# A change to a kernel

A Trainium2 kernel in raw Bass. Each change is traced through the code before it is run; then its result is given, and at the end why.

## The inputs

From the reference program:

~~~python
kernel_name = 'mk_prb_d1_jaxref_r4_515a58'
~~~

The reference program's inputs, by name, type and shape:

~~~text
L0_attn_hidden_states: float32 [1, 2048, 512]
L0_attn_w_qkv: float32 [1536, 512]
L0_attn_w_o: float32 [512, 512]
L0_ffn_gate_W_packed: int32 [4096, 256]
L0_ffn_gate_scales: float32 [4096, 16]
L0_ffn_up_W_packed: int32 [4096, 256]
L0_ffn_up_scales: float32 [4096, 16]
L0_ffn_down_W_packed: int32 [512, 2048]
L0_ffn_down_scales: float32 [512, 128]
~~~

## The kernel

This version passes the check below. Parts that the changes do not touch are left out, as marked.

~~~python
import numpy as np
import concourse.bass as bass
from concourse import mybir
from contextlib import ExitStack
F32 = mybir.dt.float32
F32R = mybir.dt.float32r
BF16 = mybir.dt.bfloat16
F16 = mybir.dt.float16
I32 = mybir.dt.int32
ALU = mybir.AluOpType
ACT = mybir.ActivationFunctionType
AX = mybir.AxisListType
P = 128
S = 2048
H = 512
NH = 16
D = H // NH
MLP = 4096
KT = H // P
TT = S // P
W = 512
TC = S // W
# ... lines 23 to 30 left out
def norm_and_project(nc, x, wqkv_t, qk_scratch, v_scratch, xn_lo_scratch, xn_hi, xn_lo):
    LOADS = 4
    PER = TT // LOADS
    UNITS_QK = 2 * KT * TC
    UNITS = UNITS_QK + TT
    SLOTS = 4
    with ExitStack() as ctx:
        def sb(name, shape, dt):
            return ctx.enter_context(nc.sbuf_tensor(name, shape, dt))
        def sem(name):
            return ctx.enter_context(nc.semaphore(name))
# ... lines 42 to 56 left out
        x_loaded = [sem(f"x_loaded{i}") for i in range(LOADS)]
# ... lines 58 to 69 left out
        projected = sem("projected")
        hi_made = sem("hi_made")
        lo_made = sem("lo_made")
        stored = [sem(f"stored{i}") for i in range(SLOTS)]
        stored_v = [sem(f"stored_v{i}") for i in range(2)]
        block = ctx.enter_context(nc.Block())
        @block.sync
        def _(sp):
            for i in range(LOADS):
                sp.dma_start(x_sb[:, i * PER:(i + 1) * PER, :],
                             x[i * PER * P:(i + 1) * PER * P, :].rearrange("(t p) h -> p t h", p=P)
                             ).then_inc(x_loaded[i], 16)
                if i < 3:
                    sp.dma_start(w_sb[:, :, i * H:(i + 1) * H],
                                 wqkv_t[:, i * H:(i + 1) * H].rearrange("(k p) o -> p k o", p=P)
                                 ).then_inc(w_loaded[i], 16)
            sp.wait_ge(xn_lo_made, TT)
            sp.dma_start(xn_lo_scratch, xn_lo[:, :, :].bitcast(F32)).then_inc(xn_lo_stored, 16)
            for u in range(UNITS):
                sp.wait_ge(hi_made, u + 1)
                sp.wait_ge(lo_made, u + 1)
                if u < UNITS_QK:
                    ot, tc = divmod(u, TC)
                    rows = slice((ot % KT) * P, (ot % KT + 1) * P)
                    for part, tile in ((0, out_hi), (1, out_lo)):
                        sp.dma_start(qk_scratch[ot // KT, part, rows, tc * W:(tc + 1) * W],
                                     tile[:, u % SLOTS, :].bitcast(F32)).then_inc(stored[u % SLOTS], 16)
                else:
                    tt = u - UNITS_QK
                    sp.dma_start(v_scratch[tt * P:(tt + 1) * P, :, :],
                                 out_v[:, tt % 2, :, :, :].rearrange("p h a d -> p h (a d)").bitcast(F32)
                                 ).then_inc(stored_v[tt % 2], 16)
            sp.wait_ge(xn_lo_stored, 16)
            for s in range(SLOTS):
                sp.wait_ge(stored[s], 32 * (UNITS_QK // SLOTS))
            for s in range(2):
                sp.wait_ge(stored_v[s], 16 * (TT // 2))
        @block.gpsimd
        def _(pool):
            nc.gpsimd.memset(ident[:, :], 0.0).then_inc(ident_made, 1)
            pool.wait_ge(ident_made, 1)
            nc.gpsimd.affine_select(out=ident[:, :], in_=ident[:, :], compare_op=ALU.not_equal, fill=1.0,
                                    base=0, pattern=[[-1, P]], channel_multiplier=1).then_inc(ident_made, 1)
        @block.scalar
        def _(act):
            for i in range(LOADS):
                act.wait_ge(stats_made, (2 * PER + 1) * (i + 1))
                cols = slice(i * PER, (i + 1) * PER)
                nc.scalar.activation(std[:, cols], var_eps[:, cols], ACT.Sqrt).then_inc(std_made, 1)
            for i in range(3):
                act.wait_ge(w_loaded[i], 16)
                nc.scalar.activation(w_hi[:, :, i * H:(i + 1) * H], w_sb[:, :, i * H:(i + 1) * H],
                                     ACT.Copy).then_inc(w_hi_made, 1)
            for tt in range(TT):
                act.wait_ge(transposed, tt + 1)
                nc.scalar.activation(xn_hi[:, :, tt * P:(tt + 1) * P],
                                     pt[:, tt % 2, :].rearrange("p (k t) -> p k t", k=KT),
                                     ACT.Copy).then_inc(xn_hi_made, 1)
            for u in range(UNITS):
                act.wait_ge(projected, u + 1)
                if u < UNITS_QK:
                    if u >= SLOTS:
                        act.wait_ge(stored[u % SLOTS], 32 * (u // SLOTS))
                    nc.scalar.activation(out_hi[:, u % SLOTS, :], pj[:, u % SLOTS, :],
                                         ACT.Copy).then_inc(hi_made, 1)
                else:
                    tt = u - UNITS_QK
                    if tt >= 2:
                        act.wait_ge(stored_v[tt % 2], 16 * (tt // 2))
                    nc.scalar.activation(out_v[:, tt % 2, :, 0, :],
                                         pj[:, u % SLOTS, :].rearrange("p (h d) -> p h d", h=NH),
                                         ACT.Copy).then_inc(hi_made, 1)
        @block.vector
        def _(dve):
            n = 0
            for i in range(LOADS):
                dve.wait_ge(x_loaded[i], 16)
# ... lines 147 to 155 left out
                cols = slice(i * PER, (i + 1) * PER)
                nc.vector.tensor_scalar(var_eps[:, cols], mean_var[:, cols, 1], EPS, None,
                                        ALU.add).then_inc(stats_made, 1)
                n += 1
                dve.wait_ge(std_made, i + 1)
                nc.vector.reciprocal(rstd[:, cols], std[:, cols]).then_inc(rstd_made, 1)
                dve.wait_ge(rstd_made, i + 1)
                for tt in range(i * PER, (i + 1) * PER):
                    nc.vector.tensor_scalar(x_sb[:, tt, :], x_sb[:, tt, :], mean_var[:, tt, 0:1],
                                            rstd[:, tt:tt + 1], ALU.subtract, ALU.mult).then_inc(xn_made, 1)
            for tt in range(TT):
                dve.wait_ge(xn_hi_made, tt + 1)
                cols = slice(tt * P, (tt + 1) * P)
                nc.vector.tensor_tensor(xn_lo[:, :, cols], pt[:, tt % 2, :].rearrange("p (k t) -> p k t", k=KT),
                                        xn_hi[:, :, cols].bitcast(F32), ALU.subtract).then_inc(xn_lo_made, 1)
                if tt % 4 == 3 and tt // 4 < 3:
                    i = tt // 4
                    dve.wait_ge(w_hi_made, i + 1)
                    cols = slice(i * H, (i + 1) * H)
                    nc.vector.tensor_tensor(w_lo[:, :, cols], w_sb[:, :, cols], w_hi[:, :, cols].bitcast(F32),
                                            ALU.subtract).then_inc(w_lo_made, 1)
            for u in range(UNITS):
# ... lines 178 to 181 left out
                else:
                    tt = u - UNITS_QK
                    nc.vector.tensor_tensor(out_v[:, tt % 2, :, 1, :],
                                            pj[:, u % SLOTS, :].rearrange("p (h d) -> p h d", h=NH),
                                            out_v[:, tt % 2, :, 0, :].bitcast(F32), ALU.subtract).then_inc(lo_made, 1)
        @block.tensor
        def _(pe):
            pe.wait_ge(ident_made, 2)
            for tt in range(TT):
# ... lines 191 to 193 left out
                for kt in range(KT):
                    par, half = divmod(kt, 2)
                    first = 2 * P * half + par
                    last = nc.tensor.transpose(pt[:, tt % 2, kt * P:(kt + 1) * P],
                                               x_sb[:, tt, first:first + 2 * P - 1:2], ident[:, :])
                last.then_inc(transposed, 1)
            pe.wait_ge(xn_lo_made, TT)
            for u in range(UNITS):
                if u % (KT * TC) == 0:
                    pe.wait_ge(w_lo_made, u // (KT * TC) + 1)
                if u >= SLOTS:
                    pe.wait_ge(lo_made, u - SLOTS + 1)
                for kt in range(KT):
                    if u < UNITS_QK:
                        ot, tc = divmod(u, TC)
                        o, t = slice(ot * P, (ot + 1) * P), slice(tc * W, (tc + 1) * W)
                        last = mm3(nc, pj[:, u % SLOTS, :], w_hi[:, kt, o], w_lo[:, kt, o],
                                   xn_hi[:, kt, t], xn_lo[:, kt, t], kt == 0, kt == KT - 1)
                    else:
                        tt = u - UNITS_QK
                        o, t = slice(2 * H, 3 * H), slice(tt * P, (tt + 1) * P)
# ... lines 215 to 221 stand in the diff
    CAP = W
    QK_BUFS = GROUP
    V_BUFS = 2
# ... lines 225 to 230 left out
    STEPS = [(qc, pair, 0 if pair < 2 * qc + 1 else W // 2) for qc in range(TC) for pair in range(2 * qc + 2)]
    NS = len(STEPS)
    WHOLE = {8, 13, 17}
    POOL_HI = set(range(NS))
    POOL_LO = {3, 6, 11, 16}
    LAST = [s for s in range(NS) if s + 1 == NS or STEPS[s + 1][0] != STEPS[s][0]]
    CHAIN = 3 * NS // 4
    BESIDE = {s: [] for s in range(NS)}
    for u in range(NU):
        ahead, s = divmod(CHAIN + u * NS // NU, NS)
# ... lines 241 to 246 stand in the diff
        return (h + whole) * parts.count(who) + parts[:part + 1].count(who) + CREDIT
    with ExitStack() as ctx:
        def sb(name, shape, dt):
            return ctx.enter_context(nc.sbuf_tensor(name, shape, dt))
        def sem(name):
            return ctx.enter_context(nc.semaphore(name))
        q_stack = [sb(f"q_stack{i}", [P, S], F32R) for i in range(QK_BUFS)]
        k_stack = [sb(f"k_stack{i}", [P, S], F32R) for i in range(QK_BUFS)]
        v_stack = [sb(f"v_stack{i}", [P, TT, VW], F32R) for i in range(V_BUFS)]
        e_sb = sb("e_sb", [P, E_BUFS, 2, W], F32)
# ... lines 257 to 262 stand in the diff
        rest2 = sb("rest2", [P, TT], F32)
        max_cols = sb("max_cols", [P, TT, P], BF16)
        ident = sb("ident_bf", [P, P], BF16)
        mask_q = sb("mask_q", [P, P], BF16)
        mask_k = sb("mask_k", [P, 2 * P], BF16)
        p_st = ctx.enter_context(nc.psum_tensor("p_st", [P, 2, 2, W], F32))
        p_s = ctx.enter_context(nc.psum_tensor("p_s", [P, 2, W], F32))
        p_o = ctx.enter_context(nc.psum_tensor("p_o", [P, 2, W], F32))
# ... lines 271 to 282 left out
        exp_done = sem("exp_done")
        hi_made = {who: sem(f"e_hi_made_{who}") for who in ("act", "pool")}
        lo_made = {who: sem(f"e_lo_made_{who}") for who in ("dve", "pool")}
# ... lines 286 to 291 stand in the diff
        def load_qk(sp, h, par):
            rows = bass.ds(h * D, D)
            for strip, part in enumerate((0, 0, 1)):
                sp.dma_start(q_stack[par][strip * D:(strip + 1) * D, :].bitcast(F32),
                             qk_scratch[0, part, rows, :]).then_inc(qk_loaded[par], 16)
# ... lines 297 to 302 stand in the diff
                             v_scratch[:, bass.ds(2 * h + part, 1), :].rearrange("(t p) a d -> p t (a d)", p=P)
                             ).then_inc(v_loaded[par], 16)
        @block.sync
        def _(sp):
            load_qk(sp, 0, 0)
# ... lines 308 to 313 stand in the diff
                    sp.wait_ge(pv_done, h * NS + E_BUFS)
                    if not (last and j + 1 >= GROUP):
                        load_v(sp, h + 1, (j + 1) % V_BUFS)
                    if not (last and j + QK_BUFS - 1 >= GROUP):
                        load_qk(sp, h + QK_BUFS - 1, (j + QK_BUFS - 1) % QK_BUFS)
                    for qc in range(TC):
# ... lines 320 to 332 stand in the diff
                return None
            return g * GROUP + j + dj, (j + dj) % GROUP, s
        def make_hi(eng, h, s):
            who, n, w = HI[s], h * NS + s, W - STEPS[s][2]
# ... lines 337 to 341 left out
            else:
                eng.sem_inc(pool_turns, 1)
                nc.gpsimd.tensor_scalar(e_hi[:, s % E_BUFS, :, 0:w], e_sb[:, s % E_BUFS, :, 0:w], 1.0, 1.0, ALU.mult,
                                        ALU.mult).then_inc(hi_made["pool"], 1)
        def make_lo(eng, h, s):
            who, w = LO[s], W - STEPS[s][2]
            eng.wait_ge(hi_made[HI[s]], made(HI, HI[s], h, s))
            eng.wait_ge(pv_done, h * NS + s + 1)
# ... lines 350 to 352 left out
        @block.gpsimd
        def _(pool):
# ... lines 355 to 376 left out
            def group(g, last):
                for j in range(GROUP):
                    for s in range(NS):
# ... lines 380 to 387 left out
            with pool.Fori(0, NH // GROUP - 1) as g:
                group(g, False)
            group(NH // GROUP - 1, True)
        @block.scalar
        def _(act):
# ... lines 393 to 396 left out
            def exps(h, s):
                qc, pair, q0 = STEPS[s]
                w = W - q0
                act.wait_ge(st_ready, h * NS + s + 1)
                before = s - E_BUFS
                if before % NS in WHOLE:
                    act.wait_ge(pv_done, h * NS + s + 1)
# ... lines 404 to 407 left out
            def lower_part(h, s):
                qc = STEPS[s][0]
                act.wait_ge(pv_done, h * NS + s + 1 + E_BUFS)
                act.wait_ge(sums_out[qc % 2], (h * 2 + qc // 2 + 1) * 16)
# ... lines 412 to 421 left out
            def group(g, last):
                for j in range(GROUP):
                    h = g * GROUP + j
                    final = last and j == GROUP - 1
                    for s in range(NS):
# ... lines 427 to 430 left out
                        if s >= NS - TC and not final:
                            max_row(h + 1, (j + 1) % QK_BUFS, s - (NS - TC))
                        if s - 1 in LAST:
                            lower_part(h, s - 1)
                    lower_part(h, NS - 1)
            with act.Fori(0, NH // GROUP - 1) as g:
                group(g, False)
            group(NH // GROUP - 1, True)
        @block.vector
        def _(dve):
            for k in k_stack:
                nc.vector.memset(k[ROWS:P, :].bitcast(F32), 0.0).then_inc(minus_one, 1)
            for v in v_stack:
                nc.vector.memset(v[:, :, D:2 * D].bitcast(F32), 0.0).then_inc(minus_one, 1)
            dve.wait_ge(minus_one, QK_BUFS + V_BUFS)
            for k in k_stack:
                nc.vector.memset(k[ROWS:ROWS + 3, :].bitcast(F32), -1.0).then_inc(minus_one, 1)
            for v in v_stack:
                nc.vector.memset(v[:, :, D:D + 1].bitcast(F32), 1.0).then_inc(minus_one, 1)
            dve.wait_ge(consts, NC)
            dve.sem_inc(lo_made["dve"], CREDIT)
            dve.sem_inc(o_free, 2)
# ... lines 453 to 457 left out
            def split_max(h, first=False):
                dve.wait_ge(maxed, (h + 1) * NU + 2)
                if not first:
# ... lines 461 to 474 left out
            def add_parts(g, h, j, qc):
                dve.wait_ge(lo_sum_made, h * TC + qc + 1)
                nc.vector.tensor_tensor(attn_t[j * D:(j + 1) * D, bass.ds(g * S + qc * W, W)],
                                        p_o[2 * D:VW, qc % 2, :], lo_sum[0:D, qc % 2, :],
                                        ALU.add).then_inc(o_free, 1)
            for u in range(NU):
                unit_max(0, u)
            split_max(0, first=True)
            for s in range(CHAIN, NS):
                for heads, u in BESIDE[s]:
                    unit_max(heads - 1, u)
# ... lines 486 to 495 stand in the diff
                            make_lo(dve, at[0], at[2])
                        for heads, u in BESIDE[s]:
                            if not (last and j + heads >= GROUP):
                                unit_max(h + heads, u)
# ... lines 500 to 505 stand in the diff
        @block.tensor
        def _(pe):
# ... lines 508 to 510 left out
            def scores(h, par, u):
# ... lines 512 to 514 left out
                last = nc.tensor.matmul(p_s[:, u % 2, 0:w], q_stack[par][0:ROWS, i * P:(i + 1) * P],
                                        k_stack[par][0:ROWS, k:k + w], start=True, stop=not diagonal)
# ... lines 517 to 520 left out
            def turn_max(h, r):
                if r == 0:
                    pe.wait_ge(max_split, h + 1)
                    pe.wait_ge(o_free, h * TC + 1)
# ... lines 525 to 529 left out
            def scores_t(h, par, s):
                qc, pair, q0 = STEPS[s]
                w = W - q0
                if pair == 0:
                    pe.wait_ge(max_rows, h * TC + qc + 2)
                pe.wait_ge(exp_done, h * NS + s + 1)
                for t in range(2):
                    kt = 2 * pair + t
                    diagonal = kt * P >= qc * W
                    last = nc.tensor.matmul(p_st[:, s % 2, t, 0:w], k_stack[par][:, kt * P:(kt + 1) * P],
                                            q_stack[par][:, qc * W + q0:(qc + 1) * W], start=True,
# ... lines 541 to 545 left out
            def product_v(h, par, s):
                qc, pair, q0 = STEPS[s]
                w = W - q0
                if pair == 0:
                    pe.wait_ge(o_free, h * TC + qc + 1)
                if s == 0:
                    pe.wait_ge(max_rows, (h + 1) * TC + 1)
                final_step = s in LAST
                if s in WHOLE:
                    pe.wait_ge(exp_done, h * NS + s + 3)
                    for t in range(2):
                        last = nc.tensor.matmul(p_o[0:VW, qc % 2, q0:], v_stack[par][:, 2 * pair + t, :].bitcast(F32),
# ... lines 558 to 562 left out
                for part, tile in ((0, e_hi), (1, e_lo)):
                    if part:
                        pe.wait_ge(lo_made[LO[s]], made(LO, LO[s], h, s))
                    for t in range(2):
                        last = nc.tensor.matmul(p_o[0:VW, qc % 2, q0:], v_stack[par][:, 2 * pair + t, :],
# ... lines 568 to 580 left out
            for s in range(CHAIN, NS):
# ... lines 582 to 585 left out
            def group(g, last):
                for j in range(GROUP):
                    h = g * GROUP + j
                    pe.wait_ge(v_loaded[j % V_BUFS], (g * (GROUP // V_BUFS) + j // V_BUFS + 1) * 32)
                    for s in range(NS):
                        if (at := ahead(g, j, s, LEAD, last)) is not None:
                            scores_t(*at)
                        for heads, u in BESIDE[s]:
                            if last and j + heads >= GROUP:
# ... lines 595 to 599 left out
                        if s >= NS - TC and not (last and j + 1 >= GROUP):
                            turn_max(h + 1, s - (NS - TC))
                        product_v(h, j % V_BUFS, s)
# ... lines 603 to 675 stand in the diff
    ROUND = PAIR * TC
    NB = 8
    REP = P // NB
# ... lines 679 to 681 left out
    with ExitStack() as ctx:
        acc = acc[:, :].rearrange("p (k t) -> p k t", k=KT)
        def sb(name, shape, dt):
# ... lines 685 to 692 stand in the diff
        weight = sb("weight", [P, 2, W], F32)
        w_hi = [sb(f"w_hi{i}", [P, 3, 2, W], F32R) for i in range(2)]
        w_lo = [sb(f"w_lo{i}", [P, 3, 2, W], F32R) for i in range(2)]
        gate = sb("gate", [P, 2, W], F32)
        poly = sb("poly", [P, 2, W], F32)
        inter = sb("inter", [P, 2, W], F32)
        i_hi = sb("i_hi", [P, 2, 2, W], F32R)
        i_lo = sb("i_lo", [P, 2, 2, W], F32R)
# ... lines 701 to 706 stand in the diff
        weight_lo = sem("weight_lo")
        gate_done = sem("gate_done")
        up_done = sem("up_done")
# ... lines 710 to 718 left out
        added = sem("added")
        out_stored = sem("out_stored")
        block = ctx.enter_context(nc.Block())
        def load_chunk(sp, c, par):
            cols = bass.ds(c * CN, CN)
            for m, pk in enumerate((gate_p, up_p)):
                sp.dma_start(packed[par][:, m, :].rearrange("p (k n) -> p k n", k=2),
                             pk[:, cols].rearrange("(k p) n -> p k n", p=P)).then_inc(loaded[par], 16)
# ... lines 727 to 740 stand in the diff
                    c = PAIR * i + half
                    if not last:
                        sp.wait_ge(weight_lo, 3 * (c + 1))
                        load_chunk(sp, c + 2, half)
            with sp.Fori(0, CHUNKS // PAIR - 1) as i:
                round_(i, False)
            for tc in range(TC):
                sp.wait_ge(added, (CHUNKS - 1) * TC + tc + 2)
                sp.dma_start(out_t[:, tc * W:(tc + 1) * W].rearrange("(k p) t -> p k t", p=P),
                             acc[:, :, tc * W:(tc + 1) * W]).then_inc(out_stored, 16)
            sp.wait_ge(out_stored, 16 * TC)
# ... lines 752 to 759 left out
        @block.scalar
        def _(act):
            def hi_weights(c, par, m, first=False):
                act.wait_ge(unpacked, 7 * (3 * c + m + 1))
                if not first:
                    act.wait_ge(*((up_done, (c - 1) * TC + 1) if m < 2 else (down_done, (c - 1) * TC + 2)))
                nc.scalar.activation(w_hi[par][:, m, :, :], weight[:, :, :], ACT.Copy,
                                     scale=CODE_SCALE).then_inc(weight_hi, 1)
            def elementwise(n, buf):
                act.wait_ge(gate_done, n + 1)
                act.wait_ge(gelu_done, n + 1)
                nc.scalar.activation(gate[:, :, :], p_gate[:, :, :], ACT.Copy).then_inc(gate_out, 1)
                nc.scalar.activation(poly[:, :, :], p_gate[:, :, :], ACT.Square).then_inc(gate_out, 1)
                act.wait_ge(poly_done, 2 * n + 2)
                act.wait_ge(i_lo_done, n + 1)
                nc.scalar.activation(inter[:, :, :], poly[:, :, :], ACT.Tanh, scale=GELU_B).then_inc(tanh_done, 1)
                act.wait_ge(inter_done, n + 2)
                act.wait_ge(down_done, n + 1)
                nc.scalar.activation(i_hi[:, buf, :, :], inter[:, :, :], ACT.Copy).then_inc(i_hi_done, 1)
            def body(i, j, final, no_weights):
                if not no_weights:
                    c, par, _ = next_chunk(i, j)
                    hi_weights(c, par, j % TC)
                if not final:
                    elementwise(ROUND * i + j + 1, (j + 1) % 2)
# ... lines 785 to 790 stand in the diff
        def _(pool):
            def elementwise(n):
                pool.wait_ge(gate_out, 2 * n + 4)
                pool.sem_inc(pool_turns, 1)
                nc.gpsimd.tensor_scalar(poly[:, :, :], poly[:, :, :], GELU_A, 1.0, ALU.mult,
                                        ALU.add).then_inc(poly_done, 1)
                pool.wait_ge(poly_done, 2 * n + 1)
                nc.gpsimd.tensor_tensor(poly[:, :, :], poly[:, :, :], gate[:, :, :], ALU.mult).then_inc(poly_done, 1)
            def body(i, j, final, no_weights):
                if not final:
                    elementwise(ROUND * i + j + 1)
            elementwise(0)
            steps(pool, body)
        @block.vector
        def _(dve):
            def unpack(c, par, m, loads, first=False):
                k = 3 * c + m
                pk = packed[par][:, m, :]
                def own(step):
                    dve.wait_ge(unpacked, 7 * k + step)
                dve.wait_ge(loaded[par], LOADED * loads)
                if not (first and m == 0):
                    own(0)
                    dve.wait_ge(weight_lo, k)
                nc.vector.tensor_scalar(high[:, :], pk, 0xF0, 12, ALU.bitwise_and,
                                        ALU.logical_shift_left).then_inc(unpacked, 1)
                nc.vector.tensor_scalar(pair[:, :], pk, 0x0F, None, ALU.bitwise_and).then_inc(unpacked, 1)
                own(2)
                nc.vector.tensor_tensor(pair[:, :], pair[:, :], high[:, :], ALU.bitwise_or).then_inc(unpacked, 1)
                own(3)
                nc.vector.tensor_scalar(magnitude[:, :], pair[:, :], 0x00070007, 9, ALU.bitwise_and,
                                        ALU.logical_shift_left).then_inc(unpacked, 1)
                nc.vector.tensor_scalar(high[:, :], pair[:, :], 0x00080008, 12, ALU.bitwise_and,
                                        ALU.logical_shift_left).then_inc(unpacked, 1)
                own(5)
                nc.vector.tensor_tensor(magnitude[:, :], magnitude[:, :], high[:, :],
# ... lines 827 to 833 stand in the diff
                nc.vector.scalar_tensor_tensor(w_lo[par][:, m, :, :], weight[:, :, :], CODE_SCALE,
                                               w_hi[par][:, m, :, :].bitcast(F32), ALU.mult,
                                               ALU.subtract).then_inc(weight_lo, 1)
            def elementwise(n, buf):
                dve.wait_ge(tanh_done, n + 1)
                nc.vector.scalar_tensor_tensor(inter[:, :, :], inter[:, :, :], 1.0, gate[:, :, :],
                                               ALU.add, ALU.mult).then_inc(gelu_done, 1)
                dve.wait_ge(gelu_done, n + 2)
                dve.wait_ge(up_done, n + 2)
                nc.vector.scalar_tensor_tensor(inter[:, :, :], inter[:, :, :], 0.5, p_up[:, :, :],
                                               ALU.mult, ALU.mult).then_inc(inter_done, 1)
                dve.wait_ge(i_hi_done, n + 1)
                nc.vector.tensor_tensor(i_lo[:, buf, :, :], inter[:, :, :], i_hi[:, buf, :, :].bitcast(F32),
                                        ALU.subtract).then_inc(i_lo_done, 1)
            def body(i, j, final, no_weights):
                n = ROUND * i + j
                if not no_weights:
                    c, par, loads = next_chunk(i, j)
                    unpack(c, par, j % TC, loads)
                    lo_weights(c, par, j % TC)
# ... lines 854 to 856 left out
                here = acc[:, :, (j % TC) * W:(j % TC + 1) * W]
                nc.vector.tensor_tensor(here, here, p_out[:, :, :], ALU.add).then_inc(added, 1)
            dve.sem_inc(gelu_done, 1)
# ... lines 860 to 868 stand in the diff
        def _(pe):
            def gate_and_up(i, j, n):
                par = j // TC % 2
                tokens = slice((j % TC) * W, (j % TC + 1) * W)
                for m, bank, free, done in ((0, p_gate, gate_out, gate_done), (1, p_up, inter_done, up_done)):
# ... lines 874 to 876 left out
                    for nt in range(2):
                        for kt in range(KT):
                            rows = slice((kt % 2) * CN + nt * P, (kt % 2) * CN + (nt + 1) * P)
                            last = mm3(nc, bank[:, nt, :], w_hi[par][:, m, kt // 2, rows],
                                       w_lo[par][:, m, kt // 2, rows], xn_hi[:, kt, tokens], xn_lo[:, kt, tokens],
                                       kt == 0, kt == KT - 1)
                    last.then_inc(done, 1)
            def down(i, j, n):
# ... lines 885 to 888 left out
                pe.wait_ge(added, n + 1)
                for ot in range(KT):
                    for nt in range(2):
                        last = mm3(nc, p_out[:, ot, :], w_hi[par][:, 2, nt, ot * P:(ot + 1) * P],
                                   w_lo[par][:, 2, nt, ot * P:(ot + 1) * P], i_hi[:, j % 2, nt, :],
                                   i_lo[:, j % 2, nt, :], nt == 0, nt == 1)
                last.then_inc(down_done, 1)
            def body(i, j, final, no_weights):
                n = ROUND * i + j
                if not final:
                    ni, nj = (i + 1, 0) if j == ROUND - 1 else (i, j + 1)
                    gate_and_up(ni, nj, n + 1)
# ... lines 901 to 922 stand in the diff
    from concourse import mybir as _mybir
    from concourse.bass_utils import run_bass_kernel_spmd as _run
    a = {k[3:]: _np.asarray(v) for k, v in inputs.items()}
    x = a["attn_hidden_states"].reshape(S, H)
    def by_tiles(w):
        return w.reshape(MLP // (2 * P), P, 2, -1).transpose(3, 0, 2, 1).reshape(w.shape[1], MLP)
    laid = {
        "x": x,
        "x_t": x.T,
        "wqkv_t": a["attn_w_qkv"].T.reshape(H // 2, 2, 3 * H).transpose(1, 0, 2).reshape(H, 3 * H),
        "wo_t": a["attn_w_o"].T,
        "gate_p": by_tiles(a["ffn_gate_W_packed"]),
        "up_p": by_tiles(a["ffn_up_W_packed"]),
        "gate_up_s": _np.stack([by_tiles(a["ffn_gate_scales"]), by_tiles(a["ffn_up_scales"])])
        .reshape(2, 2, H // 64, MLP),
        "down_p": a["ffn_down_W_packed"].T,
        "down_s": a["ffn_down_scales"].T,
# ... lines 940 to 942 left out
    for name, v in laid.items():
        v = _np.ascontiguousarray(v)
        arrays[f"in_{name}"] = v
        args.append(nc.dram_tensor(f"in_{name}", v.shape, _mybir.dt.from_np(v.dtype), kind="ExternalInput").ap())
    args.append(nc.dram_tensor("out_t", (H, S), _mybir.dt.float32, kind="ExternalOutput").ap())
    layer(nc, *args)
    r = _run(nc, [arrays], core_ids=[0])
    return _np.ascontiguousarray(r.results[0]["out_t"].T).reshape(1, S, H)
~~~

## The check

Each version is built for the chip and then run in the instruction-level simulator with its race detector on. The run must end, and the outputs must be finite and agree with the reference within bounds. A version can fail by a data race, a semaphore race, a deadlock, NaN or inf, wrong values, a read of memory that it has not written, or a refusal by the build. The simulator fills memory that was never written with NaN and refuses most reads of bytes that still belong to an earlier tile.

## Change 1, to the kernel above

~~~diff
--- before.py
+++ after.py
@@ -215,7 +215,7 @@
                         last = mm3(nc, pj[:, u % SLOTS, :], xn_hi[:, kt, t], xn_lo[:, kt, t],
                                    w_hi[:, kt, o], w_lo[:, kt, o], kt == 0, kt == KT - 1)
                 last.then_inc(projected, 1)
-def attention(nc, qk_scratch, v_scratch, sum_scratch, attn_t):
+def attention(nc, qk_scratch, v_scratch, sum_scratch, wo_t, wo_sb, attn_t):
     GROUP = 4
     ROWS = 3 * D
     VW = 3 * D
@@ -241,6 +241,12 @@
         BESIDE[s].append((2 - ahead, u))
     HI = [None if s in WHOLE else "pool" if s in POOL_HI else "act" for s in range(NS)]
     LO = [None if s in WHOLE else "pool" if s in POOL_LO else "dve" for s in range(NS)]
+    NORMALISE = [[] for s in range(NS)]
+    for n in range((NH // GROUP - 1) * TC):
+        NORMALISE[2 + n].append((n // TC, n % TC))
+    for qc in range(TC - 1):
+        NORMALISE[LAST[qc] + 4].append((NH // GROUP - 1, qc))
+    ORDER = [piece for pieces in NORMALISE for piece in pieces] + [(NH // GROUP - 1, TC - 1)]
     CREDIT = 4
     def made(parts, who, h, s):
         whole, part = divmod(s, NS)
@@ -257,6 +263,7 @@
         e_hi = sb("e_hi", [P, E_BUFS, 2, W], F32R)
         e_lo = sb("e_lo", [P, E_BUFS, 2, W], F32R)
         lo_sum = sb("lo_sum", [D + 1, 2, W], F32)
+        recip = sb("recip", [P, W], F32)
         max_part = sb("max_part", [P, TT, TC], F32)
         row_max = sb("row_max", [P, TT], F32)
         rest1 = sb("rest1", [P, TT], F32)
@@ -286,6 +293,11 @@
         pv_done = sem("pv_done")
         lo_sum_made = sem("lo_sum_made")
         o_free = sem("o_free")
+        rows_loaded = [sem(f"rows_loaded{g}") for g in range(NH // GROUP - 1)]
+        last_rows = sem("last_rows")
+        inverted = sem("inverted")
+        normalised = sem("normalised")
+        wo_loaded = sem("wo_loaded")
         sums_out = [sem(f"sums_out{i}") for i in range(2)]
         block = ctx.enter_context(nc.Block())
         NC = 6
@@ -297,6 +309,10 @@
             for strip, part in enumerate((0, 1, 0)):
                 sp.dma_start(k_stack[par][strip * D:(strip + 1) * D, :].bitcast(F32),
                              qk_scratch[1, part, rows, :]).then_inc(qk_loaded[par], 16)
+        sum_rows = [t[:, :].bitcast(F32) for t in (q_stack[0], k_stack[0], q_stack[1], k_stack[1])]
+        def load_sums(sp, h, loaded, cols=slice(0, S)):
+            sp.dma_start(sum_rows[h // GROUP][h % GROUP * D:(h % GROUP + 1) * D, cols],
+                         sum_scratch[h, cols].partition_broadcast(D)).then_inc(loaded, 16)
         def load_v(sp, h, par):
             for part, col in ((0, 2 * D), (1, 0)):
                 sp.dma_start(v_stack[par][:, :, col:col + D].bitcast(F32),
@@ -308,6 +324,21 @@
             load_v(sp, 0, 0)
             for h in range(1, QK_BUFS - 1):
                 load_qk(sp, h, h)
+            sp.dma_start(wo_sb[:, :, :], wo_t.rearrange("(k p) o -> p k o", p=P)).then_inc(wo_loaded, 16)
+            def sums_of_earlier_heads(h):
+                for sums in sums_out:
+                    sp.wait_ge(sums, 16 * (TC // 2 * h + 1))
+                j = h % GROUP
+                if j == 1:
+                    for e in range(2 * GROUP):
+                        load_sums(sp, e, rows_loaded[e // GROUP])
+                elif j == 2:
+                    for e in range(2 * GROUP, 3 * GROUP):
+                        load_sums(sp, e, rows_loaded[2])
+                    for e in range(3 * GROUP, h):
+                        load_sums(sp, e, last_rows)
+                elif j == 3:
+                    load_sums(sp, h - 1, last_rows)
             def group(g, last):
                 for j in range(GROUP):
                     h = g * GROUP + j
@@ -320,13 +351,17 @@
                         sp.wait_ge(lo_sum_made, h * TC + qc + 1)
                         sp.dma_start(sum_scratch[bass.ds(h, 1), qc * W:(qc + 1) * W],
                                      lo_sum[D:D + 1, qc % 2, :]).then_inc(sums_out[qc % 2], 16)
+                        if last and qc == 0 and j > 0:
+                            sums_of_earlier_heads(h)
+                        if last and j == GROUP - 1:
+                            sp.wait_ge(sums_out[qc % 2], 16 * (h * (TC // 2) + qc // 2 + 2))
+                            load_sums(sp, h, last_rows, slice(qc * W, (qc + 1) * W))
             sp.sem_inc(sums_out[0], 16)
             sp.sem_inc(sums_out[1], 16)
             with sp.Fori(0, NH // GROUP - 1) as g:
                 group(g, False)
             group(NH // GROUP - 1, True)
-            for s in sums_out:
-                sp.wait_ge(s, 16 * (NH * TC // 2 + 1))
+            sp.wait_ge(wo_loaded, 16)
         def ahead(g, j, s, steps, last):
             dj, s = divmod(s + steps, NS)
             if last and j + dj >= GROUP:
@@ -486,10 +521,27 @@
             for s in range(LO_LEAD):
                 if LO[s] == "dve":
                     make_lo(dve, 0, s)
+            def normalise(g, qc):
+                cols = slice(qc * W, (qc + 1) * W)
+                if g < NH // GROUP - 1:
+                    dve.wait_ge(rows_loaded[g], 16 * GROUP)
+                else:
+                    dve.wait_ge(last_rows, 16 * (GROUP + qc))
+                    dve.wait_ge(o_free, (NH - 1) * TC + qc + 3)
+                n = ORDER.index((g, qc))
+                if n:
+                    dve.wait_ge(normalised, n)
+                nc.vector.reciprocal(recip[:, :], sum_rows[g][:, cols]).then_inc(inverted, 1)
+                dve.wait_ge(inverted, n + 1)
+                chunk = attn_t[:, g * S + qc * W:g * S + (qc + 1) * W]
+                nc.vector.tensor_tensor(chunk, chunk, recip[:, :], ALU.mult).then_inc(normalised, 1)
             def group(g, last):
                 for j in range(GROUP):
                     h = g * GROUP + j
                     for s in range(NS):
+                        if last and j == GROUP - 1:
+                            for piece in NORMALISE[s]:
+                                normalise(*piece)
                         if s == CHAIN and not (last and j + 1 >= GROUP):
                             split_max(h + 1)
                         if (at := ahead(g, j, s, LO_LEAD, last)) is not None and LO[at[2]] == "dve":
@@ -500,6 +552,8 @@
                         if s - 1 in LAST:
                             add_parts(g, h, j, STEPS[s - 1][0])
                     add_parts(g, h, j, TC - 1)
+                if last:
+                    normalise(g, TC - 1)
             with dve.Fori(0, NH // GROUP - 1) as g:
                 group(g, False)
             group(NH // GROUP - 1, True)
@@ -603,73 +657,8 @@
             with pe.Fori(0, NH // GROUP - 1) as g:
                 group(g, False)
             group(NH // GROUP - 1, True)
-def output_projection(nc, x_t, wo_t, sum_scratch, rsum_scratch, xn_lo_scratch, xn_lo, acc):
-    SUMS = NH * S // P
-    with ExitStack() as ctx:
-        def sb(name, shape, dt):
-            return ctx.enter_context(nc.sbuf_tensor(name, shape, dt))
-        def sem(name):
-            return ctx.enter_context(nc.semaphore(name))
-        sums = sb("sums", [P, SUMS], F32)
-        rsums = sb("rsums", [P, SUMS], F32)
-        wo_sb = sb("wo_sb", [P, KT, H], F32)
-        rows = sb("rsum_rows", [P, NH // 4, S], F32)
-        xt_sb = sb("xt_sb", [P, KT, S], F32)
-        po = ctx.enter_context(nc.psum_tensor("po", [P, 2, KT, W], F32))
-        loaded = sem("sums_loaded")
-        wo_loaded = sem("wo_loaded")
-        x_loaded = sem("xt_loaded")
-        xn_lo_loaded = sem("xn_lo_loaded")
-        inverted = sem("inverted")
-        stored = sem("rsums_stored")
-        rows_loaded = [sem(f"rows_loaded{g}") for g in range(NH // 4)]
-        normalised = sem("normalised")
-        projected = sem("o_projected")
-        added = sem("o_added")
-        block = ctx.enter_context(nc.Block())
-        @block.sync
-        def _(sp):
-            sp.dma_start(sums[:, :], sum_scratch.rearrange("h (a b) -> (h a) b", b=SUMS)).then_inc(loaded, 16)
-            sp.dma_start(wo_sb[:, :, :], wo_t.rearrange("(k p) o -> p k o", p=P)).then_inc(wo_loaded, 16)
-            sp.dma_start(xt_sb[:, :, :], x_t.rearrange("(k p) t -> p k t", p=P)).then_inc(x_loaded, 16)
-            sp.dma_start(xn_lo[:, :, :].bitcast(F32), xn_lo_scratch).then_inc(xn_lo_loaded, 16)
-            sp.wait_ge(inverted, 1)
-            sp.dma_start(rsum_scratch.rearrange("h (a b) -> (h a) b", b=SUMS), rsums[:, :]).then_inc(stored, 16)
-            sp.wait_ge(stored, 16)
-            for g in range(NH // 4):
-                for j in range(4):
-                    sp.dma_start(rows[j * D:(j + 1) * D, g, :],
-                                 rsum_scratch[4 * g + j, :].partition_broadcast(D)).then_inc(rows_loaded[g], 16)
-            sp.wait_ge(xn_lo_loaded, 16)
-        @block.vector
-        def _(dve):
-            dve.wait_ge(loaded, 16)
-            nc.vector.reciprocal(rsums[:, :], sums[:, :]).then_inc(inverted, 1)
-            for g in range(NH // 4):
-                dve.wait_ge(rows_loaded[g], 64)
-                cols = slice(g * S, (g + 1) * S)
-                nc.vector.tensor_tensor(acc[:, cols], acc[:, cols], rows[:, g, :],
-                                        ALU.mult).then_inc(normalised, 1)
-            dve.wait_ge(x_loaded, 16)
-            for tc in range(TC):
-                dve.wait_ge(projected, tc + 1)
-                t = slice(tc * W, (tc + 1) * W)
-                nc.vector.tensor_tensor(acc[:, :].rearrange("p (k t) -> p k t", k=KT)[:, :, t], xt_sb[:, :, t],
-                                        po[:, tc % 2, :, :], ALU.add).then_inc(added, 1)
-        @block.tensor
-        def _(pe):
-            pe.wait_ge(wo_loaded, 16)
-            pe.wait_ge(normalised, NH // 4)
-            for tc in range(TC):
-                if tc >= 2:
-                    pe.wait_ge(added, tc - 1)
-                for ot in range(KT):
-                    for g in range(NH // 4):
-                        last = nc.tensor.matmul(po[:, tc % 2, ot, :], wo_sb[:, g, ot * P:(ot + 1) * P],
-                                                acc[:, g * S + tc * W:g * S + (tc + 1) * W],
-                                                start=g == 0, stop=g == NH // 4 - 1)
-                last.then_inc(projected, 1)
-def feed_forward(nc, gate_p, up_p, gate_up_s, down_p, down_s, xn_hi, xn_lo, acc, out_t):
+def project_and_feed_forward(nc, x_t, xn_lo_scratch, gate_p, up_p, gate_up_s, down_p, down_s, xn_hi, xn_lo, wo_sb,
+                             acc, out_t):
     CN = 2 * P
     CHUNKS = MLP // CN
     PAIR = 2
@@ -685,8 +674,9 @@
             return ctx.enter_context(nc.sbuf_tensor(name, shape, dt))
         def sem(name):
             return ctx.enter_context(nc.semaphore(name))
-        packed = [sb(f"packed{i}", [P, 3, W], I32) for i in range(2)]
-        scales = [sb(f"scales{i}", [P, 3, W], F32) for i in range(2)]
+        packed = [sb("packed", [P, 3, W], I32)[:, :, :], wo_sb[:, 0:3, :].bitcast(I32)]
+        scales = [sb(f"scales{i}", [P, 2, W], F32) for i in range(2)]
+        down_scales = [sb("down_scales", [P, W], F32)[:, :], wo_sb[:, 3, :]]
         high = sb("high", [P, W], I32)
         pair = sb("pair", [P, W], I32)
         magnitude = sb("magnitude", [P, W], I32)
@@ -701,6 +691,15 @@
         p_gate = ctx.enter_context(nc.psum_tensor("p_gate", [P, 2, W], F32))
         p_up = ctx.enter_context(nc.psum_tensor("p_up", [P, 2, W], F32))
         p_out = ctx.enter_context(nc.psum_tensor("p_out", [P, KT, W], F32))
+        xt_slots = [gate, poly, inter, scales[1]]
+        def xt_slot(tc, half):
+            return xt_slots[2 * (tc % 2) + half][:, :, :]
+        def wo_banks(tc, half):
+            return p_out[:, 2 * half:2 * half + 2, :] if tc % 2 else (p_gate, p_up)[half][:, :, :]
+        xt_loaded = [sem(f"xt_loaded{tc}") for tc in range(TC)]
+        xn_lo_loaded = sem("xn_lo_loaded")
+        wo_projected = sem("wo_projected")
+        wo_added = sem("wo_added")
         loaded = [sem(f"ffn_loaded{i}") for i in range(2)]
         unpacked = sem("unpacked")
         weight_hi = sem("weight_hi")
@@ -727,14 +726,25 @@
             sp.dma_start(packed[par][:, 2, :], down_p[bass.ds(c * P, P), :]).then_inc(loaded[par], 16)
             for b in range(NB):
                 rows = slice(b * REP, (b + 1) * REP)
-                sp.dma_start(scales[par][rows, 0:2, :].rearrange("p m (k n) -> p m k n", k=2),
+                sp.dma_start(scales[par][rows, :, :].rearrange("p m (k n) -> p m k n", k=2),
                              gate_up_s[:, :, b, cols].partition_broadcast(REP)).then_inc(loaded[par], 16)
-                sp.dma_start(scales[par][rows, 2, :], down_s[bass.ds(c * NB + b, 1), :].rearrange("a h -> (a h)")
+                sp.dma_start(down_scales[par][rows, :], down_s[bass.ds(c * NB + b, 1), :].rearrange("a h -> (a h)")
                              .partition_broadcast(REP)).then_inc(loaded[par], 16)
         LOADED = 16 * (3 + 2 * NB)
         @block.sync
         def _(sp):
             load_chunk(sp, 0, 0)
+            for tc in range(TC):
+                for half in range(2):
+                    if tc >= 2:
+                        sp.wait_ge(wo_added, 2 * (tc - 2) + half + 1)
+                    rows = slice(half * 2 * P, (half + 1) * 2 * P)
+                    sp.dma_start(xt_slot(tc, half), x_t[rows, tc * W:(tc + 1) * W]
+                                 .rearrange("(k p) t -> p k t", p=P)).then_inc(xt_loaded[tc], 16)
+                if tc == 1:
+                    sp.dma_start(xn_lo[:, :, :].bitcast(F32), xn_lo_scratch).then_inc(xn_lo_loaded, 16)
+            sp.wait_ge(wo_projected, 2 * TC)
+            sp.wait_ge(wo_added, 2 * TC)
             load_chunk(sp, 1, 1)
             def round_(i, last):
                 for half in range(PAIR):
@@ -785,6 +795,7 @@
             act.sem_inc(gate_out, 2)
             for m in range(3):
                 hi_weights(0, 0, m, first=True)
+            act.wait_ge(wo_added, 2 * TC)
             elementwise(0, 0)
             steps(act, body)
         @block.gpsimd
@@ -827,7 +838,7 @@
                                         ALU.bitwise_or).then_inc(unpacked, 1)
                 own(6)
                 codes = magnitude[:, :].bitcast(F16).rearrange("p (n a) -> p a n", a=2)
-                sc = scales[par][:, m, :].unsqueeze(1).broadcast_to([P, 2, W])
+                sc = (scales[par][:, m, :] if m < 2 else down_scales[par]).unsqueeze(1).broadcast_to([P, 2, W])
                 nc.vector.tensor_tensor(weight[:, :, :], codes, sc, ALU.mult).then_inc(unpacked, 1)
             def lo_weights(c, par, m):
                 dve.wait_ge(weight_hi, 3 * c + m + 1)
@@ -860,9 +871,15 @@
             dve.sem_inc(i_lo_done, 1)
             dve.sem_inc(inter_done, 1)
             dve.sem_inc(added, 1)
-            for m in range(3):
-                unpack(0, 0, m, 1, first=True)
-                lo_weights(0, 0, m)
+            for tc in range(TC):
+                if tc < 3:
+                    unpack(0, 0, tc, 1, first=True)
+                    lo_weights(0, 0, tc)
+                dve.wait_ge(xt_loaded[tc], 32)
+                for half in range(2):
+                    dve.wait_ge(wo_projected, 2 * tc + half + 1)
+                    nc.vector.tensor_tensor(acc[:, 2 * half:2 * half + 2, tc * W:(tc + 1) * W], xt_slot(tc, half),
+                                            wo_banks(tc, half), ALU.add).then_inc(wo_added, 1)
             elementwise(0, 0)
             steps(dve, body)
         @block.tensor
@@ -901,22 +918,35 @@
                 down(i, j, n)
             pe.sem_inc(up_done, 1)
             pe.sem_inc(down_done, 2)
+            for tc in range(TC):
+                for half in range(2):
+                    if tc >= 2:
+                        pe.wait_ge(wo_added, 2 * (tc - 2) + half + 1)
+                    for i in range(2):
+                        ot = 2 * half + i
+                        for g in range(KT):
+                            last = nc.tensor.matmul(wo_banks(tc, half)[:, i, :], wo_sb[:, g, ot * P:(ot + 1) * P],
+                                                    acc[:, g, tc * W:(tc + 1) * W], start=g == 0, stop=g == KT - 1)
+                    last.then_inc(wo_projected, 1)
+            pe.wait_ge(xn_lo_loaded, 16)
+            pe.wait_ge(wo_added, 2 * (TC - 1))
             gate_and_up(0, 0, 0)
+            pe.wait_ge(wo_added, 2 * TC)
             steps(pe, body)
 def layer(nc, x, x_t, wqkv_t, wo_t, gate_p, up_p, gate_up_s, down_p, down_s, out_t):
     qk_scratch = nc.dram_tensor("qk_scratch", (2, 2, H, S), F32).ap()
     v_scratch = nc.dram_tensor("v_scratch", (S, 2 * NH, D), F32).ap()
     sum_scratch = nc.dram_tensor("sum_scratch", (NH, S), F32).ap()
-    rsum_scratch = nc.dram_tensor("rsum_scratch", (NH, S), F32).ap()
     xn_lo_scratch = nc.dram_tensor("xn_lo_scratch", (P, KT, S), F32).ap()
     with nc.sbuf_tensor("xn_hi", [P, KT, S], F32R) as xn_hi:
         with nc.sbuf_tensor("xn_lo_made", [P, KT, S], F32R) as xn_lo:
             norm_and_project(nc, x, wqkv_t, qk_scratch, v_scratch, xn_lo_scratch, xn_hi, xn_lo)
-        with nc.sbuf_tensor("acc", [P, KT * S], F32) as acc:
-            attention(nc, qk_scratch, v_scratch, sum_scratch, acc)
+        with (nc.sbuf_tensor("acc", [P, KT * S], F32) as acc,
+              nc.sbuf_tensor("wo_sb", [P, KT, H], F32) as wo_sb):
+            attention(nc, qk_scratch, v_scratch, sum_scratch, wo_t, wo_sb, acc)
             with nc.sbuf_tensor("xn_lo", [P, KT, S], F32R) as xn_lo:
-                output_projection(nc, x_t, wo_t, sum_scratch, rsum_scratch, xn_lo_scratch, xn_lo, acc)
-                feed_forward(nc, gate_p, up_p, gate_up_s, down_p, down_s, xn_hi, xn_lo, acc, out_t)
+                project_and_feed_forward(nc, x_t, xn_lo_scratch, gate_p, up_p, gate_up_s, down_p, down_s,
+                                         xn_hi, xn_lo, wo_sb, acc, out_t)
 def kernel(**inputs):
     import numpy as _np
     import concourse.bacc as _bacc
~~~

### Trace

1. Hunks in order.
 - `attention` gains `wo_t, wo_sb`.
 - `NORMALISE` and `ORDER` schedule 16 pieces. `recip` [P, 512] F32 is new, with semaphores `rows_loaded`, `last_rows`, `inverted`, `normalised`, `wo_loaded`.
 - `sum_rows` views `q_stack[0]`, `k_stack[0]`, `q_stack[1]`, `k_stack[1]`; `load_sums` broadcasts from `sum_scratch` into them.
 - The sync queue loads `wo_sb` before the groups and the sums during the last group; its final wait is now on `wo_loaded`.
 - The vector engine gains `normalise`.
 - `output_projection` is removed, and its matmuls and residual add move into the feed-forward block.
 - `packed[1]` and `down_scales[1]` alias `wo_sb`; `xt_slots` aliases `gate, poly, inter, scales[1]`; `wo_banks` aliases `p_gate`, `p_up`, `p_out`.
 - Sync, scalar, vector and tensor streams gain waits on `wo_projected`, `wo_added`, `xt_loaded`, `xn_lo_loaded`.
 - `layer` drops `rsum_scratch` and allocates `wo_sb` beside `acc`.

2. Normalising order. The step counts per `qc` are 2, 4, 6, 8, so NS = 20 and `LAST` = 1, 5, 11, 19. Pieces for g = 0..2 sit at s = 2..13; (3,0), (3,1), (3,2) sit at s = 5, 9, 15; (3,3) comes last. `ORDER` lists them in that traversal, so n runs 0..15 in program order. `dve.wait_ge(normalised, n)` protects `recip` against its previous reader, and `dve.wait_ge(inverted, n + 1)` orders the reciprocal before the multiply. For (3,3), `o_free` must reach 15*4 + 3 + 3 = 66, which is the credit 2 plus 64 calls of `add_parts`. That value is reached. At (3,0) the need is 63 = 2 + 61, and the 61st `add_parts` (head 15, qc 0) is issued at s = 2, before s = 5.

3. Are the stacks free when the sums overwrite them? In the last group, head 12 uses slot 0 and head 13 slot 1. At j = 1 the load follows `sp.wait_ge(lo_sum_made, h * TC + qc + 1)` with h = 13, hence head 13's first value products, so head 12's products and scores precede it on the tensor queue, where matmuls complete in program order. Slot 1 is overwritten at j = 2, behind head 14's first `lo_sum_made`. The guarded `load_qk` puts no later head into these slots. Head order closes this one.

4. Do the sum stores land before the reads? For h = 13 the wait is 16*(2*13 + 1) = 432 on each semaphore: 16 of credit plus 26 stores. Head 13's own qc 0 store has been issued on `sums_out[0]` by then, but `act.wait_ge(sums_out[qc % 2], (h * 2 + qc // 2 + 1) * 16)` required 432 before `lo_sum` was written. So both counts mean complete earlier heads.

5. `last_rows` collects heads 12, 13, 14, then four column pieces of head 15. The waits are 16*4 to 16*7, the right totals. Could piece qc 1 fill the count for piece qc 0? Sync issues piece 1 after `lo_sum_made` and `sums_out[1]`, without waiting on `last_rows`; the Trainium skill's DMA page warns that two in-flight DMAs sharing one semaphore can satisfy an intermediate count early. It is a possible semaphore race, depending on whether two broadcasts overlap. It stands as a lesser suspicion.

6. Residual slots. tc 0 uses `gate`, `poly`; tc 1 uses `inter`, `scales[1]`; tc 2 and 3 repeat them after `sp.wait_ge(wo_added, 2 * (tc - 2) + half + 1)`. Two loads give each `xt_loaded[tc]` 32, which the vector engine awaits. The scalar engine waits `wo_added` 8 before `elementwise(0, 0)` writes `gate`, and the pool's `poly` work follows `gate_out`. `load_chunk(sp, 1, 1)` waits `wo_projected` 8 and `wo_added` 8, so `wo_sb` and `scales[1]` are dead by then. Shapes agree: H = W = 512, thus `wo_sb[:, 0:3, :]` is [P, 3, 512].

7. PSUM. Even tc use `p_gate` for half 0 and `p_up` for half 1; odd tc use `p_out` banks 0-1 and 2-3. Each matmul output is one 512-column bank with its own start flag. tc 2 half 0 waits `wo_added` 1, the add that drained `p_gate`. `gate_and_up(0, 0, 0)` follows `wo_added` 6, which covers tc 2 in both of its halves, and `steps` follows 8. No bank is written while read.

8. What else do the projection matmuls read? `acc[:, g, tc * W:(tc + 1) * W]` for all four g, in both halves, since half selects only output rows `ot` = 0, 1 or 2, 3. The vector add writes `acc[:, 2 * half:2 * half + 2, tc * W:(tc + 1) * W]`, which is the same storage, g = 0, 1 for half 0 and g = 2, 3 for half 1. Does half 0's add wait until half 1's matmuls have finished reading g = 0, 1?

9. Trip tc = 0. The tensor engine does half 0 (8 matmuls), increments `wo_projected` to 1, and goes straight on to half 1, whose guard `if tc >= 2` does not apply. The vector engine does `unpack` and `lo_weights` for m = 0, waits `xt_loaded[0]` 32, then for half 0 waits `wo_projected` 2*0 + 0 + 1 = 1 and writes `acc[:, 0:2, 0:512]`. Half 1's matmuls read `acc[:, 0, 0:512]` and `acc[:, 1, 0:512]`, and only `wo_projected` 2 would mark them done. `unpack` waits on loads, `lo_weights` on the scalar engine, and `xt_loaded[0]` on DMAs with no wait on the tensor engine, so no transitive path orders them. Delay by the unpack work is only timing.

10. Middle and last trips. At tc = 2 the tensor engine's half 1 waits `wo_added` 2, which concerns tc 0 only; the vector half 0 needs `wo_projected` 5, while half 1 signals 6. At tc = 3 the pair is 7 and 8. Here the vector engine has no unpack in front and follows the tensor engine closely, so half 0's write to `acc[:, 0:2, 1536:2048]` falls while half 1 is reading it. The architecture page says engines run in parallel with ordering only from semaphores, so all four trips leave a read and a write unordered. The removed code waited `projected` at `tc + 1`, raised after all `ot`, and had no such split.

11. Remaining places. `xn_lo` is loaded once and awaited by `pe.wait_ge(xn_lo_loaded, 16)`. `wo_loaded` is awaited by sync before the attention block ends; the block boundary precedes its readers. Reciprocal reads `sum_rows` F32 views in SBUF, which is legal for VectorE. The SBUF total cannot be formed, as `E_BUFS` is not printed.

12. Weighing. The unordered write and read of `acc` between the two halves hold on every schedule as a missing order, and the race detector should name it. Damaged values are a consequence if the overlap hits. The `last_rows` count comes earlier in program order but is only possible. The forecast is a data race on `acc`.

Verdict before the run: it fails with a data race (chance of passing: 4 in 100).

### Result

The version failed with a semaphore race.

~~~text
SemaphoreRace: SP (I-1821) increments semaphore 154:last_rows from 64 to 80 and is not ordered after DVE (I-5699)'s wait for it >= 64, which can be met by SP (I-1802) (incremented it to 16), SP (I-1803) (incremented it to 32), SP (I-1815) (incremented it to 48), SP (I-1817) (incremented it to 64) and also by SP (I-1803) (incremented it to 32), SP (I-1815) (incremented it to 48), SP (I-1817) (incremented it to 64) and this update: on hardware the wait may pass after either.
~~~

## Trying a fix

Step 5 suspected this: I-1821, head 15's qc 1 piece, takes `last_rows` to 80 and could replace I-1802 in the 64 awaited for qc 0. Each piece must await earlier loads. Steps 9 and 10's separate `acc` race is mended too: both adds await both halves.

~~~diff
--- before.py
+++ after.py
@@ -356,4 +356,5 @@
                         if last and j == GROUP - 1:
                             sp.wait_ge(sums_out[qc % 2], 16 * (h * (TC // 2) + qc // 2 + 2))
+                            sp.wait_ge(last_rows, 16 * (GROUP - 1 + qc))
                             load_sums(sp, h, last_rows, slice(qc * W, (qc + 1) * W))
             sp.sem_inc(sums_out[0], 16)
@@ -878,5 +879,5 @@
                 dve.wait_ge(xt_loaded[tc], 32)
                 for half in range(2):
-                    dve.wait_ge(wo_projected, 2 * tc + half + 1)
+                    dve.wait_ge(wo_projected, 2 * tc + 2)
                     nc.vector.tensor_tensor(acc[:, 2 * half:2 * half + 2, tc * W:(tc + 1) * W], xt_slot(tc, half),
                                             wo_banks(tc, half), ALU.add).then_inc(wo_added, 1)
~~~

Sync awaits 48, 64, 80 and 96, all from loads already issued, so each later increment follows those the vector engine counts, and no cycle arises. Awaiting `wo_projected` 2, 4, 6 and 8 puts both halves' reads before either write of `acc`; the tensor guards look back two trips, so that wait ends too. No space is added. The remaining risk is another fault hidden behind the first message. Chance of passing: 86 in 100.

The patched version passed the check.

The run confirms that the patched version passes; it was not run on a chip. The patch cures the fault. It gives up the overlap of successive head 15 loads and of half 0's add with half 1's matmuls. "Each piece must await earlier loads" is too strong: 64 counts all four loads up to piece qc 0, so the wait for 48 is surplus. No run tested the `wo_projected` hunk alone.

## Why change 1 failed

The Trainium skill's DMA page states the rule: with two DMAs in flight on one semaphore, a later one's increments can meet an intermediate count. In the removed `output_projection`, `loaded`, `stored` and each `rows_loaded[g]` were awaited only at their full totals.

A chip would be exposed too: the page reports stale data on trn2 from such sharing. Here the reciprocal could read old bytes in `k_stack[1]`; not run.

The trace in hindsight. Step 5 found the right lines and the missing order, then set them aside as "a lesser suspicion", "depending on whether two broadcasts overlap". Step 12 repeated this as "only possible". It was assumed that the overlap itself must be shown, while the absent order is enough. Step 5's totals are right as sums of the intended DMAs, but it asked only whether the count for piece qc 0, 64, can be met early; 80 and 96 are intermediate counts too, of a semaphore ending at 112.

Step 12 then ranked by supposed certainty, while both faults were missing orders and the attention block comes first.

The second fault, steps 8 to 10, stands by the code: half 0's add writes `acc` chunks that half 1's matmuls may still be reading. Step 10's claim that at tc = 3 the write "falls while half 1 is reading it" is not shown, since that add also waits for `xt_loaded[3]`; only the missing order is. No run reported it. The patched version does not have it, since both adds of a trip wait for `2 * tc + 2`.

To carry over. When several DMAs increment one semaphore, check every wait below the final total: if a later DMA can be issued before that wait passes and before the DMAs it counts have landed, its increments can replace an earlier DMA's, and this is a fault without any proof of overlap.
